# Expert phase: row stores moved onto the sync queue next to the expert loads, with the load/store order and the store semaphore's counting reworked

A Trainium2 kernel in raw Bass, reviewed for correctness before it was run.

## The reference

~~~python
import numpy as np
import jax
import jax.numpy as jnp
def _softmax(x, axis=-1):
    return jax.nn.softmax(x, axis=axis)
def _gelu(x):
    return jax.nn.gelu(x, approximate=True)
def _silu(x):
    return jax.nn.silu(x)
def _sigmoid(x):
    return jax.nn.sigmoid(x)
def _layernorm(x, axis=-1, eps=1e-05):
    m = jnp.mean(x, axis=axis, keepdims=True)
    v = jnp.var(x, axis=axis, keepdims=True)
    return (x - m) / jnp.sqrt(v + eps)
def _scatter_add(tgt, idx, src, axis=0):
    return tgt.at[idx].add(src)
def _segment_sum(src, seg, n):
    return jax.ops.segment_sum(src, seg, n)
kernel_name = 'mk_prb_d2_jaxref_r4_73667d'
def setup_inputs(seed: int=0):
    np.random.seed(seed)
    _w = jnp.asarray
    def _L0_attn_setup():
        import jax, jax.numpy as jnp
        import numpy as np
        EMB, HEADS = (256, 16)
        S = EMB // HEADS
        key = jax.random.key(seed)
        ks = jax.random.split(key, 7)
        b, t = (2, 512)
        sc = 0.02
        return {'x': jax.random.normal(ks[0], (b, t, EMB), jnp.float32), 'W_down': jax.random.normal(ks[1], (EMB, EMB), jnp.float32) * sc, 'tokeys': jax.random.normal(ks[2], (HEADS, S, S), jnp.float32) * sc, 'toqueries': jax.random.normal(ks[3], (HEADS, S, S), jnp.float32) * sc, 'tovalues': jax.random.normal(ks[4], (HEADS, S, S), jnp.float32) * sc, 'W_unify': jax.random.normal(ks[5], (EMB, EMB), jnp.float32) * sc, 'b_unify': jax.random.normal(ks[6], (EMB,), jnp.float32) * sc}
    _L0_attn_in = _L0_attn_setup()
    def _L0_ffn_setup():
        import jax, jax.numpy as jnp
        import numpy as np
        N_EXPERTS = 16
        TOPK = 2
        CAPACITY_FACTOR = 1.0
        EPS_GATE = 1e-06
        LN_EPS = 1e-05
        key = jax.random.key(seed)
        ks = jax.random.split(key, 8)
        B, S, D, F, E = (4, 512, 256, 1024, N_EXPERTS)
        Fp = F // E
        s = 0.02
        return {'x': jax.random.normal(ks[0], (B, S, D), dtype=jnp.float32), 'wg': s * jax.random.normal(ks[1], (D, E), dtype=jnp.float32), 'bg': jnp.zeros((E,), dtype=jnp.float32), 'w1': s * jax.random.normal(ks[2], (E, D, Fp), dtype=jnp.float32), 'b1': jnp.zeros((E, Fp), dtype=jnp.float32), 'w2': s * jax.random.normal(ks[3], (E, Fp, D), dtype=jnp.float32), 'b2': jnp.zeros((E, D), dtype=jnp.float32), 'gamma': jnp.ones((D,), dtype=jnp.float32), 'beta': jnp.zeros((D,), dtype=jnp.float32)}
    _L0_ffn_in = _L0_ffn_setup()
    def _L1_attn_setup():
        import jax, jax.numpy as jnp
        import numpy as np
        from jax import lax
        B, T, D, H, K = (4, 512, 256, 1024, 3)
        EPS = 1e-06
        def _rmsnorm(z, w):
            return z * lax.rsqrt(jnp.mean(z * z, axis=-1, keepdims=True) + EPS) * w
        key = jax.random.key(seed)
        ks = jax.random.split(key, 12)
        return {'x': jax.random.normal(ks[0], (B, T, D), jnp.float32), 'norm_w': jnp.ones((D,), jnp.float32), 'conv_w': jax.random.normal(ks[1], (D, 1, K), jnp.float32) * 0.1, 'conv_b': jax.random.normal(ks[2], (D,), jnp.float32) * 0.01, 'a': jnp.tanh(jax.random.normal(ks[3], (D,), jnp.float32)), 'b': jax.random.normal(ks[4], (D,), jnp.float32), 'mlp_norm_w': jnp.ones((D,), jnp.float32), 'w_gate': jax.random.normal(ks[5], (D, H), jnp.float32) * D ** (-0.5), 'b_gate': jnp.zeros((H,), jnp.float32), 'w_up': jax.random.normal(ks[6], (D, H), jnp.float32) * D ** (-0.5), 'b_up': jnp.zeros((H,), jnp.float32), 'w_down': jax.random.normal(ks[7], (H, D), jnp.float32) * H ** (-0.5), 'b_down': jnp.zeros((D,), jnp.float32)}
    _L1_attn_in = _L1_attn_setup()
    def _L1_ffn_setup():
        import jax, jax.numpy as jnp
        import numpy as np
        B, T, C, E, K, CAP, H = (8, 512, 256, 8, 2, 1024, 1024)
        key = jax.random.key(seed)
        ks = jax.random.split(key, 6)
        s = 0.02
        return {'x': jax.random.normal(ks[0], (B, T, C), jnp.float32), 'rw1': s * jax.random.normal(ks[1], (C, H), jnp.float32), 'rb1': jnp.zeros((H,), jnp.float32), 'rw2': s * jax.random.normal(ks[2], (H, E), jnp.float32), 'rb2': jnp.zeros((E,), jnp.float32), 'ew1': s * jax.random.normal(ks[3], (E, C, H), jnp.float32), 'eb1': jnp.zeros((E, H), jnp.float32), 'ew2': s * jax.random.normal(ks[4], (E, H, C), jnp.float32), 'eb2': jnp.zeros((E, C), jnp.float32)}
    _L1_ffn_in = _L1_ffn_setup()
    _d = {'L0_attn_x': _L0_attn_in['x'], 'L0_attn_W_down': _L0_attn_in['W_down'], 'L0_attn_tokeys': _L0_attn_in['tokeys'], 'L0_attn_toqueries': _L0_attn_in['toqueries'], 'L0_attn_tovalues': _L0_attn_in['tovalues'], 'L0_attn_W_unify': _L0_attn_in['W_unify'], 'L0_attn_b_unify': _L0_attn_in['b_unify'], 'L0_ffn_wg': _L0_ffn_in['wg'], 'L0_ffn_bg': _L0_ffn_in['bg'], 'L0_ffn_w1': _L0_ffn_in['w1'], 'L0_ffn_b1': _L0_ffn_in['b1'], 'L0_ffn_w2': _L0_ffn_in['w2'], 'L0_ffn_b2': _L0_ffn_in['b2'], 'L0_ffn_gamma': _L0_ffn_in['gamma'], 'L0_ffn_beta': _L0_ffn_in['beta'], 'L1_attn_norm_w': _L1_attn_in['norm_w'], 'L1_attn_conv_w': _L1_attn_in['conv_w'], 'L1_attn_conv_b': _L1_attn_in['conv_b'], 'L1_attn_a': _L1_attn_in['a'], 'L1_attn_b': _L1_attn_in['b'], 'L1_attn_mlp_norm_w': _L1_attn_in['mlp_norm_w'], 'L1_attn_w_gate': _L1_attn_in['w_gate'], 'L1_attn_b_gate': _L1_attn_in['b_gate'], 'L1_attn_w_up': _L1_attn_in['w_up'], 'L1_attn_b_up': _L1_attn_in['b_up'], 'L1_attn_w_down': _L1_attn_in['w_down'], 'L1_attn_b_down': _L1_attn_in['b_down'], 'L1_ffn_rw1': _L1_ffn_in['rw1'], 'L1_ffn_rb1': _L1_ffn_in['rb1'], 'L1_ffn_rw2': _L1_ffn_in['rw2'], 'L1_ffn_rb2': _L1_ffn_in['rb2'], 'L1_ffn_ew1': _L1_ffn_in['ew1'], 'L1_ffn_eb1': _L1_ffn_in['eb1'], 'L1_ffn_ew2': _L1_ffn_in['ew2'], 'L1_ffn_eb2': _L1_ffn_in['eb2']}
    _x0 = _d['L0_attn_x']
    _d['L0_attn_x'] = jax.random.normal(jax.random.fold_in(jax.random.key(seed), 1), (1, 4096, 256), dtype=_x0.dtype)
    del _x0
    return _d
def reference(L0_attn_x, L0_attn_W_down, L0_attn_tokeys, L0_attn_toqueries, L0_attn_tovalues, L0_attn_W_unify, L0_attn_b_unify, L0_ffn_wg, L0_ffn_bg, L0_ffn_w1, L0_ffn_b1, L0_ffn_w2, L0_ffn_b2, L0_ffn_gamma, L0_ffn_beta, L1_attn_norm_w, L1_attn_conv_w, L1_attn_conv_b, L1_attn_a, L1_attn_b, L1_attn_mlp_norm_w, L1_attn_w_gate, L1_attn_b_gate, L1_attn_w_up, L1_attn_b_up, L1_attn_w_down, L1_attn_b_down, L1_ffn_rw1, L1_ffn_rb1, L1_ffn_rw2, L1_ffn_rb2, L1_ffn_ew1, L1_ffn_eb1, L1_ffn_ew2, L1_ffn_eb2):
    def _L0_attn_ref(x, W_down, tokeys, toqueries, tovalues, W_unify, b_unify):
        import jax, jax.numpy as jnp
        import numpy as np
        EMB, HEADS = (256, 16)
        S = EMB // HEADS
        b, t, e = x.shape
        h, s = (HEADS, S)
        scale = s ** (-0.25)
        xd = (x @ W_down).reshape(b, t, h, s)
        keys = jnp.einsum('bthk,hik->bthi', xd, tokeys) * scale
        queries = jnp.einsum('bthk,hik->bthi', xd, toqueries) * scale
        values = jnp.einsum('bthk,hik->bthi', xd, tovalues)
        dot = jnp.einsum('bqhs,bkhs->bhqk', queries, keys)
        attn = jax.nn.softmax(dot, axis=-1)
        out = jnp.einsum('bhqk,bkhs->bqhs', attn, values).reshape(b, t, e)
        return out @ W_unify + b_unify
    def _L0_ffn_ref(x, wg, bg, w1, b1, w2, b2, gamma, beta):
        import jax, jax.numpy as jnp
        import numpy as np
        N_EXPERTS = 16
        TOPK = 2
        CAPACITY_FACTOR = 1.0
        EPS_GATE = 1e-06
        LN_EPS = 1e-05
        B, S, D = x.shape
        E = wg.shape[1]
        capacity = int(CAPACITY_FACTOR * B)
        scores = jax.nn.softmax(x @ wg + bg, axis=-1)
        _, top_i = jax.lax.top_k(scores, TOPK)
        mask = jax.nn.one_hot(top_i, E, dtype=scores.dtype).sum(-2)
        masked = scores * mask
        denom = masked.sum(0, keepdims=True) + EPS_GATE
        route = masked / denom * capacity
        route_e = jnp.transpose(route, (2, 0, 1))
        max_len = S // 2
        _, seq_ids = jax.lax.top_k(route_e, max_len)
        seq_ids = jnp.sort(seq_ids, axis=-1)
        b_idx = jnp.arange(B)[None, :, None]
        xg = x[b_idx, seq_ids]
        h = jnp.einsum('ebld,edf->eblf', xg, w1) + b1[:, None, None, :]
        h = jax.nn.gelu(h, approximate=False)
        out = jnp.einsum('eblf,efd->ebld', h, w2) + b2[:, None, None, :]
        outs = jnp.zeros_like(x).at[b_idx, seq_ids].add(out)
        z = x + outs
        mu = z.mean(-1, keepdims=True)
        var = ((z - mu) ** 2).mean(-1, keepdims=True)
        return (z - mu) / jnp.sqrt(var + LN_EPS) * gamma + beta
    def _L1_attn_ref(x, norm_w, conv_w, conv_b, a, b, mlp_norm_w, w_gate, b_gate, w_up, b_up, w_down, b_down):
        import jax, jax.numpy as jnp
        import numpy as np
        from jax import lax
        B, T, D, H, K = (4, 512, 256, 1024, 3)
        EPS = 1e-06
        def _rmsnorm(z, w):
            return z * lax.rsqrt(jnp.mean(z * z, axis=-1, keepdims=True) + EPS) * w
        y = _rmsnorm(x, norm_w)
        y_conv = lax.conv_general_dilated(y.transpose(0, 2, 1), conv_w, window_strides=(1,), padding=[(K // 2, K // 2)], dimension_numbers=('NCH', 'OIH', 'NCH'), feature_group_count=D) + conv_b[None, :, None]
        y_conv = y_conv.transpose(0, 2, 1)
        s = jnp.tanh(a)
        by = b * y
        def step(h, by_t):
            h = s * h + by_t
            return (h, h)
        _, y_ssm = lax.scan(step, jnp.zeros((x.shape[0], x.shape[2]), x.dtype), by.transpose(1, 0, 2))
        y_ssm = y_ssm.transpose(1, 0, 2)
        x = x + y_conv + y_ssm
        z = _rmsnorm(x, mlp_norm_w)
        h = jax.nn.silu(z @ w_gate + b_gate) * (z @ w_up + b_up)
        return x + h @ w_down + b_down
    def _L1_ffn_ref(x, rw1, rb1, rw2, rb2, ew1, eb1, ew2, eb2):
        import jax, jax.numpy as jnp
        import numpy as np
        B, T, C, E, K, CAP, H = (8, 512, 256, 8, 2, 1024, 1024)
        Bx, Tx, Cx = x.shape
        N = Bx * Tx
        logits = jax.nn.relu(x @ rw1 + rb1) @ rw2 + rb2
        vals, ids = jax.lax.top_k(logits, K)
        probs = jax.nn.softmax(vals, axis=-1)
        ids_f = ids.reshape(N * K)
        probs_f = probs.reshape(N * K)
        xr = jnp.repeat(x.reshape(N, Cx), K, axis=0)
        m = jax.nn.one_hot(ids_f, E, dtype=jnp.int32)
        pos = jnp.cumsum(m, axis=0) - 1
        pos_tok = jnp.take_along_axis(pos, ids_f[:, None], axis=1)[:, 0]
        keep = (pos_tok < CAP).astype(x.dtype)
        pos_c = jnp.clip(pos_tok, 0, CAP - 1)
        disp = jnp.zeros((E, CAP, Cx), x.dtype).at[ids_f, pos_c].add(xr * keep[:, None])
        h = jax.nn.relu(jnp.einsum('enc,ech->enh', disp, ew1) + eb1[:, None, :])
        eo = jnp.einsum('enh,ehc->enc', h, ew2) + eb2[:, None, :]
        y = eo[ids_f, pos_c] * (probs_f * keep)[:, None]
        return y.reshape(Bx, Tx, K, Cx).sum(axis=2)
    x = L0_attn_x
    xn = _layernorm(x, axis=-1)
    x = x + _L0_attn_ref(xn, L0_attn_W_down, L0_attn_tokeys, L0_attn_toqueries, L0_attn_tovalues, L0_attn_W_unify, L0_attn_b_unify) + _L0_ffn_ref(xn, L0_ffn_wg, L0_ffn_bg, L0_ffn_w1, L0_ffn_b1, L0_ffn_w2, L0_ffn_b2, L0_ffn_gamma, L0_ffn_beta)
    xn = _layernorm(x, axis=-1)
    x = x + _L1_attn_ref(xn, L1_attn_norm_w, L1_attn_conv_w, L1_attn_conv_b, L1_attn_a, L1_attn_b, L1_attn_mlp_norm_w, L1_attn_w_gate, L1_attn_b_gate, L1_attn_w_up, L1_attn_b_up, L1_attn_w_down, L1_attn_b_down) + _L1_ffn_ref(xn, L1_ffn_rw1, L1_ffn_rb1, L1_ffn_rw2, L1_ffn_rb2, L1_ffn_ew1, L1_ffn_eb1, L1_ffn_ew2, L1_ffn_eb2)
    return x
_drawn_inputs = setup_inputs
def setup_inputs(seed=0):
    import zlib
    import numpy as np
    out = dict(_drawn_inputs(seed))
    spreads = {'L0_ffn_bg': (0.0, 0.1),
     'L0_ffn_b1': (0.0, 0.578),
     'L0_ffn_b2': (0.0, 0.1),
     'L0_ffn_gamma': (1.0, 0.2),
     'L0_ffn_beta': (0.0, 0.1),
     'L1_attn_norm_w': (1.0, 0.2),
     'L1_attn_mlp_norm_w': (1.0, 0.2),
     'L1_attn_b_gate': (0.0, 0.378),
     'L1_attn_b_up': (0.0, 0.416),
     'L1_attn_b_down': (0.0, 0.347),
     'L1_ffn_rb1': (0.0, 0.468),
     'L1_ffn_rb2': (0.0, 0.1),
     'L1_ffn_eb1': (0.0, 0.8),
     'L1_ffn_eb2': (0.0, 0.555)}
    factors = {'L0_attn_W_down': 8.0,
     'L0_attn_tokeys': 8.0,
     'L0_attn_toqueries': 8.0,
     'L0_attn_tovalues': 8.0,
     'L0_attn_W_unify': 8.0,
     'L0_attn_b_unify': 5.113,
     'L1_attn_conv_b': 8.0,
     'L1_ffn_rw1': 3.063,
     'L1_ffn_rw2': 2.759,
     'L1_ffn_ew1': 3.222}
    for name, (base, spread) in spreads.items():
        noise = np.random.default_rng([zlib.crc32(name.encode()), seed]).standard_normal(out[name].shape)
        drawn = base * np.exp(spread * noise) if base else spread * noise
        out[name] = jnp.asarray(drawn.astype(out[name].dtype))
    for name, factor in factors.items():
        out[name] = (out[name] * factor).astype(out[name].dtype)
    return out
~~~

## The kernel before

This version passed the check below.

Parts that the change does not touch are left out, as marked.

~~~python
from contextlib import ExitStack
import concourse.bass as bass
from concourse import mybir
F32 = mybir.dt.float32
F32R = mybir.dt.float32r
BF16 = mybir.dt.bfloat16
I32 = mybir.dt.int32
U32 = mybir.dt.uint32
ALU = mybir.AluOpType
ACT = mybir.ActivationFunctionType
AX = mybir.AxisListType
P = 128
T = 4096
C = 256
KC = C // P
NT = T // P
CH = 512
NCH = T // CH
TC = CH // P
HEADS = 16
D = C // HEADS
LN_EPS = 1e-5
# ... lines 23 to 26 left out
CAP = 1024
HID = 1024
MH = HID // P
# ... lines 30 to 39 left out
class Phase:
# ... lines 41 to 46 left out
    def sb(self, name, shape, dt=F32):
        return self.stack.enter_context(self.nc.sbuf_tensor(f"{self.name}_{name}", shape, dt))
    def ps(self, name, shape=(P, CH), dt=F32):
        return self.stack.enter_context(self.nc.psum_tensor(f"{self.name}_{name}_sums", list(shape), dt))
    def sem(self, name):
        return self.stack.enter_context(self.nc.semaphore(f"{self.name}_{name}"))
    def block(self):
        return self.stack.enter_context(self.nc.Block())
def front_phase(nc, x, w_down, head_weights, wg, bg, consts, CST, X, XN, XNT, V, SC, q_scratch, k_scratch):
    with Phase(nc, "front") as ph:
        WD = ph.sb("w_down", [P, KC, C])
        WG = ph.sb("w_gate", [P, KC, E0])
        BG = ph.sb("b_gate", [P, E0])
        HW = ph.sb("head_weights", [P, 3, KC, D])
        BLK = ph.sb("block_diagonal", [P, 3 * KC, P])
        BD = ph.sb("block_diagonal_t", [P, 3 * KC, P])
        STATS = ph.sb("stats", [P, TC, 6])
        MV = ph.sb("mean_var", [P, TC, 2])
        VAR = ph.sb("variance", [P, TC])
        STD = ph.sb("deviation", [P, TC])
        RSTD = ph.sb("rstd", [P, TC])
        XG = [ph.sb(f"xn_chunk{k}", [P, TC, C]) for k in range(2)]
        XT = [ph.sb(f"xn_t_chunk{k}", [P, KC, CH]) for k in range(2)]
        XD = ph.sb("x_down_t", [P, KC, CH])
        HI = [ph.sb(f"high{k}", [P, 4, CH], F32R) for k in range(2)]
        LO = [ph.sb(f"low{k}", [P, 4, CH], F32R) for k in range(2)]
        TP = [ph.ps(f"transposed{k}") for k in range(KC)]
        XDP = [ph.ps(f"x_down{k}") for k in range(KC)]
        QKP = [ph.ps(f"queries_keys{k}") for k in range(2)]
        VP = ph.ps("values")
        GP = ph.ps("gate")
# ... lines 78 to 104 left out
        def _(sp):
# ... lines 106 to 109 left out
            sp.dma_start(WG[:, :, :], wg.rearrange("(k p) n -> p k n", p=P)).then_inc(w_in, 16)
            sp.dma_start(BG[:, :], bg.rearrange("(a n) -> a n", a=1).to_broadcast([P, E0])).then_inc(w_in, 16)
            with sp.Fori(0, NCH // 2) as i:
                for k in range(2):
                    n = 2 * i + k
                    sp.wait_ge(xg_ready, (n + 1) * TC)
                    sp.dma_start(XN[:, bass.ds(n * TC, TC), :], XG[k][:, :, :]).then_inc(stored[k], 16)
                    sp.wait_ge(xt_ready, (n + 2) * KC)
                    sp.dma_start(XNT[:, :, bass.ds(n * CH, CH)], XT[k][:, :, :]).then_inc(stored[k], 16)
                    sp.wait_ge(lo_done, (n + 1) * 4 + 2)
                    for m in range(KC):
# ... lines 121 to 124 left out
            for k in range(2):
                sp.wait_ge(stored[k], 32 * (NCH // 2) + 16)
                sp.wait_ge(parts_out[k], 128 * (NCH // 2) + 16)
        @block.gpsimd
# ... lines 129 to 182 left out
        def _(act):
# ... lines 184 to 192 left out
            with act.Fori(0, NCH // 2) as i:
                for k in range(2):
                    n = 2 * i + k
                    act.wait_ge(var_ready, n + 1)
                    nc.scalar.activation(STD[:, :], VAR[:, :], ACT.Sqrt).then_inc(std_ready, 1)
                    act.wait_ge(stored[k], 32 * i + 16)
                    for m in range(KC):
                        act.wait_ge(t_ready, n * KC + m + 1)
# ... lines 201 to 213 left out
        def _(dve):
# ... lines 215 to 225 left out
            with dve.Fori(0, NCH // 2) as i:
                link.start(i * 8)
                for k in range(2):
# ... lines 229 to 240 left out
                    link(nc.vector.reciprocal(RSTD[:, :], STD[:, :]))
                    dve.wait_ge(stored[k], 32 * i + 16)
                    for j in range(TC):
                        nc.vector.tensor_scalar(XG[k][:, j, :], X[:, bass.ds(n * TC + j, 1), :].rearrange("p a c -> p (a c)"),
# ... lines 245 to 295 left out
def select_phase(nc, CST, SC, MASKT):
    BITS = 30
    with Phase(nc, "select") as ph:
        shape = [P, E0, NT]
        FIRST, SECOND, EQ, REST, ROUTE, GE = (ph.sb(n, shape) for n in ("first", "second", "eq", "rest", "route", "ge"))
        BEST1, BEST2, INDEX, TOK = (ph.sb(n, [P, NT]) for n in ("best1", "best2", "index", "token"))
        CUR, CAND, BIT, TAKE = (ph.sb(n, [P, E0], I32) for n in ("threshold", "candidate", "bit", "take"))
        COUNT, NEED = ph.sb("count", [P, E0]), ph.sb("need", [P, E0])
        MASK = ph.sb("mask", shape, BF16)
        LARGE = ph.sb("large", shape, I32)
        IDB = ph.sb("ident_bf16", [P, P], BF16)
        TOTALS = ph.ps("totals")
        MT = [ph.ps(f"mask_t{k}", dt=BF16) for k in range(2)]
# ... lines 309 to 387 left out
def ffn0_phase(nc, w1, b1, w2, b2, gamma, beta, b_unify, CST, MASKT, X, XN, XNT):
    MF = F0 // P
    with Phase(nc, "ffn0") as ph:
# ... lines 391 to 394 left out
        ROWS = ph.sb("gamma_beta_bias", [P, 3, C])
        EXPB = ph.sb("expand_bf16", [E0, MF, P], BF16)
        MC = [ph.sb(f"mask_chunk{k}", [E0, CH]) for k in range(2)]
        MCB = [ph.sb(f"mask_chunk_bf16_{k}", [E0, CH], BF16) for k in range(2)]
        G = [ph.sb(f"gelu{k}", [P, CH]) for k in range(2)]
        GM = ph.sb("masked", [P, MF, CH])
        Z = ph.sb("z", [P, TC, C])
        STATS, MV = ph.sb("stats", [P, TC, 6]), ph.sb("mean_var", [P, TC, 2])
        VAR, STD, RSTD = (ph.sb(n, [P, TC]) for n in ("variance", "deviation", "rstd"))
        HP = [ph.ps(f"hidden{k}") for k in range(2)]
        MP = [ph.ps(f"mask{k}") for k in range(2)]
        OP = [ph.ps(f"out{k}") for k in range(2)]
# ... lines 407 to 415 left out
        def _(sp):
            for k in range(KC):
                sp.dma_start(W1[:, k, :].rearrange("p (e f) -> p e f", e=E0),
                             w1[:, k * P:(k + 1) * P, :].rearrange("e p f -> p e f")).then_inc(w_in, 16)
            sp.dma_start(W2[:, :, :], w2.rearrange("(m a) f n -> (a f) m n", m=MF)).then_inc(w_in, 16)
            sp.dma_start(B1[:, :], b1.rearrange("(m a) f -> (a f) m", m=MF),
                         allow_slow_non_contiguous=True).then_inc(w_in, 16)
            sp.dma_start(B2[:, :], b2).then_inc(w_in, 16)
            for n, row in enumerate((gamma, beta, b_unify)):
                sp.dma_start(ROWS[:, n, :], row.rearrange("(a n) -> a n", a=1).to_broadcast([P, C])).then_inc(w_in, 16)
            sp.wait_ge(w_in, 8 * 16)
        @block.gpsimd
        def _(pool):
            with pool.Fori(0, NCH // 2) as i:
                for k in range(2):
                    n = 2 * i + k
                    pool.wait_ge(out_used, n + 1)
                    for chunk in (MC[k], MCB[k]):
                        nc.gpsimd.tensor_copy(chunk[:, :], MASKT[:, bass.ds(n * CH, CH)]).then_inc(mc_ready, 1)
        @block.tensor
        def _(pe):
            pe.wait_ge(w_in, 8 * 16)
            pe.wait_ge(exp_ready, 1)
            with pe.Fori(0, NCH // 2) as i:
                for k in range(2):
                    n = 2 * i + k
                    pe.wait_ge(mc_ready, 2 * (n + 1))
                    for m in range(MF):
# ... lines 444 to 449 left out
                        nc.tensor.matmul(MP[m % 2][:, :], EXPB[:, m, :], MCB[k][:, :],
                                         start=True, stop=True).then_inc(m_ready, 1)
                    pe.wait_ge(gm_done, (n + 1) * MF + 2)
                    pe.wait_ge(out_used, n + 2)
# ... lines 454 to 517 left out
def attention_phase(nc, q_scratch, k_scratch, V, ATT, CST, H=HEADS):
    NCH, NU, NA, NB = T // CH, T // CH, (CH // P) * (T // CH), 3
    R = 2 * NCH
    with Phase(nc, "attention") as ph:
        sb, ps, sem = ph.sb, ph.ps, ph.sem
        QOP = [sb(f"q_operand{b}", [P, T], F32R) for b in range(2)]
        KOP = [sb(f"k_operand{b}", [P, T], F32R) for b in range(2)]
        PR = sb("probs", [P, 8, CH])
        VH = [sb(f"v_head{b}", [P, NT, 32]) for b in range(2)]
        O4 = [sb(f"o_parts{b}", [P, CH]) for b in range(2)]
        MPART = [sb(f"max_parts{b}", [P, 4, 8]) for b in range(2)]
        M4 = sb("row_max", [P, 4])
        MSPLIT = sb("neg_max_split", [P, 4, 2], F32R)
        MROW = [sb(f"neg_max_row{b}", [2, CH], F32R) for b in range(2)]
        RDEN = sb("recip_den", [P, 4])
        ST = [ps(f"scores_t{b}", [P, CH]) for b in range(NB)]
        SA = [ps(f"scores_q{b}", [P, CH]) for b in range(NB)]
        OP = ps("o_psum", [P, CH])
        MISC = ps("misc_psum", [P, CH])
# ... lines 537 to 554 left out
        NI, LOAD = H // 2, 7 * 16
        APART = 2 * R * NA
        def load_head(sp, h, b):
            q, k = QOP[b][:, :].bitcast(F32), KOP[b][:, :].bitcast(F32)
            for row, part_q, part_k in ((0, 1, 0), (D, 0, 0), (2 * D, 0, 1)):
                sp.dma_start(q[row:row + D, :], q_scratch[part_q, bass.ds(h * D, D), :]).then_inc(loaded[b], 16)
                sp.dma_start(k[row:row + D, :], k_scratch[part_k, bass.ds(h * D, D), :]).then_inc(loaded[b], 16)
            sp.dma_start(q[48:50, :], k[50:52, :]).then_inc(loaded[b], 16)
        def load_max_rows(sp, b, c, row, count):
            sp.wait_ge(mrow_copied, count)
# ... lines 565 to 567 left out
        def _(sp):
# ... lines 569 to 581 left out
            for b in range(2):
                sp.wait_ge(loaded[b], LOAD * (NI + 1 - b))
                sp.wait_ge(mrow_loaded[b], 16 * (NI * NCH + 1 - b))
        @block.gpsimd
        def _(pool):
# ... lines 587 to 592 left out
            for n, (where, value) in enumerate(fills):
                if n:
                    pool.wait_ge(ones_set, n)
                nc.gpsimd.memset(where, value).then_inc(ones_set, 1)
            def stage(h, b):
                nc.gpsimd.tensor_copy(VH[b][:, :, 0:D], V[:, :, bass.ds(h * D, D)]).then_inc(vh_ready[b], 1)
            pool.wait_ge(ones_set, 10)
            stage(0, 0)
# ... lines 601 to 608 left out
        def _(pe):
            def max_scores(r, a, count):
# ... lines 611 to 613 left out
                nc.tensor.matmul(SA[buffer][:, :], QOP[b][:, c * CH + qt * P:c * CH + (qt + 1) * P],
                                 KOP[b][:, k * CH:(k + 1) * CH],
                                 start=True, stop=True).then_inc(sa_ready, 1)
            def score_tile(r, kt, count):
                b, c, buffer = r // NCH, r % NCH, (r * NT + kt) % NB
                pe.wait_ge(exp_done, count + (r * NT + kt < (R * NT) % NB))
                nc.tensor.matmul(ST[buffer][:, :], KOP[b][:, kt * P:(kt + 1) * P],
                                 QOP[b][:, c * CH:(c + 1) * CH], start=True, stop=True).then_inc(st_ready, 1)
            def pv_unit(b, u, exps):
                pe.wait_ge(exp_done, exps)
# ... lines 624 to 637 left out
            def sum_parts(par, copies, rows_out):
                pe.wait_ge(o_copied, copies)
                pe.wait_ge(mrow_copied, rows_out)
                for j in range(4):
                    mm = nc.tensor.matmul(MISC[:, j * 32:j * 32 + D + 1], O4[par][:, j * P:(j + 1) * P],
                                          CST[:, SUMCOL:SUMCOL + D + 1], start=True, stop=True)
                mm.then_inc(sel_ready, 1)
            pe.wait_ge(loaded[0], LOAD)
            for a in range(NA):
                max_scores(0, a, a + 1)
# ... lines 648 to 653 left out
            with pe.Fori(0, NI) as i:
                for r in range(R):
                    b = r // NCH
                    if r == NCH - 2:
                        pe.wait_ge(loaded[1], (i + 1) * LOAD)
                    if r == R - 2:
                        pe.wait_ge(loaded[0], (i + 2) * LOAD)
                    if r % NCH == 0:
                        pe.wait_ge(vh_ready[b], i + 1)
                    for u in range(NU):
# ... lines 664 to 672 left out
                        if u == 0:
                            pe.wait_ge(o_copied, i * R + r + 1)
                        pv_unit(b, u, i * (R * NT) + r * NT + 4 * u + 4 + NB)
                        if u == 1:
# ... lines 677 to 681 left out
        def _(act):
            act.sem_inc(exp_done, NB)
            def copy_parts(par, units):
                act.wait_ge(pv_done, units)
                nc.scalar.copy(O4[par][:, :], OP[:, :]).then_inc(o_copied, 1)
            def copy_max_rows(row, count):
                act.wait_ge(mt_ready, count)
# ... lines 689 to 745 left out
def unify_phase(nc, w_unify, norm_w, CST, ATT, X, XN1, XT1, YT, DISP):
    with Phase(nc, "unify") as ph:
        WU = ph.sb("w_unify", [P, KC, C])
        NW = ph.sb("norm_w", [P, KC])
        AC = ph.sb("attention_chunk", [P, TC, C])
        AT = ph.sb("attention_t", [P, KC, CH])
        XG = ph.sb("xn_chunk", [P, TC, C])
        YG = ph.sb("y_chunk", [P, TC, C])
        STATS, MV = ph.sb("stats", [P, TC, 6]), ph.sb("mean_var", [P, TC, 2])
        VAR, STD, RSTD, MS, RMS, RRMS = (ph.sb(n, [P, TC]) for n in
                                         ("variance", "deviation", "rstd", "mean_square", "rms", "recip_rms"))
        ZERO = ph.sb("zero", [P, 1024])
        TP = [ph.ps(f"transposed{k}") for k in range(KC)]
        UP = [ph.ps(f"unified{k}") for k in range(2)]
        NP = [ph.ps(f"norm_transposed{k}") for k in range(2 * KC)]
# ... lines 761 to 768 left out
        def _(sp):
# ... lines 770 to 774 left out
            for n in range(rows.shape[0]):
                sp.dma_start(rows[n], ZERO[:, :]).then_inc(cleared, 16)
            sp.wait_ge(cleared, 16 * rows.shape[0])
        @block.gpsimd
        def _(pool):
            nc.gpsimd.memset(ZERO[:, :], 0.0).then_inc(zero_set, 1)
            pool.wait_ge(zero_set, 1)
            nc.gpsimd.memset(YT[:, :, 0:1], 0.0)
            pool.wait_ge(w_in, 32)
            nc.gpsimd.memset(YT[:, :, T + 1:T + 2], 0.0).then_inc(zero_set, 1)
            with pool.Fori(0, NCH) as n:
                pool.wait_ge(at_ready, (n + 1) * KC)
# ... lines 787 to 791 left out
                pool.wait_ge(xg_ready, n + 1)
                nc.gpsimd.tensor_copy(XN1[:, bass.ds(n * TC, TC), :], XG[:, :, :]).then_inc(xn_kept, 1)
        @block.tensor
        def _(pe):
# ... lines 796 to 880 left out
def router_phase(nc, rw1, rb1, rw2, rb2, conv_w, conv_b, a, b, CST, XT1, YT, X2T, LG):
    with Phase(nc, "router") as ph:
# ... lines 883 to 886 left out
        CW = ph.sb("conv_w", [P, KC, 3])
        CB, AV, BV, S = (ph.sb(n, [P, KC]) for n in ("conv_b", "a", "b", "decay"))
        RH = ph.sb("hidden", [P, MH, CH])
        HP = [ph.ps(f"hidden{k}") for k in range(3)]
        LP = [ph.ps(f"logits{k}") for k in range(2)]
# ... lines 892 to 896 left out
        NW_IN = 8 * 16
        @block.sync
        def _(sp):
            sp.dma_start(W1[:, :, :], rw1.rearrange("(k p) n -> p k n", p=P)).then_inc(w_in, 16)
            sp.dma_start(W2[:, :, :], rw2.rearrange("(m p) e -> p m e", p=P)).then_inc(w_in, 16)
            sp.dma_start(B1[:, :], rb1.rearrange("(m p) -> p m", p=P), allow_slow_non_contiguous=True).then_inc(w_in, 16)
            sp.dma_start(B2[:, :], rb2.rearrange("(o e) -> o e", o=1).to_broadcast([P, E1])).then_inc(w_in, 16)
            sp.dma_start(CW[:, :, :], conv_w.rearrange("(k p) o w -> p k (o w)", p=P)).then_inc(w_in, 16)
            for dst, src in ((CB, conv_b), (AV, a), (BV, b)):
# ... lines 906 to 908 left out
        def _(pe):
            pe.wait_ge(w_in, NW_IN)
            with pe.Fori(0, NCH) as n:
# ... lines 912 to 919 left out
                for j in range(TC):
                    for m in range(MH):
                        mm = nc.tensor.matmul(LP[0][:, j * E1:(j + 1) * E1], RH[:, m, j * P:(j + 1) * P], W2[:, m, :],
                                              start=(m == 0), stop=(m == MH - 1))
                mm.then_inc(l_ready, 1)
        @block.scalar
        def _(act):
# ... lines 927 to 929 left out
            with act.Fori(0, NCH) as n:
                for m in range(MH):
                    act.wait_ge(h_ready, n * MH + m + 1)
                    act.wait_ge(l_copied, n + 1)
                    nc.scalar.activation(RH[:, m, :], HP[m % 3][:, :], ACT.Relu, bias=B1[:, m:m + 1]).then_inc(r_done, 1)
                act.wait_ge(l_ready, n + 1)
                nc.scalar.copy(LG[:, :, bass.ds(n * TC, TC)].rearrange("p e t -> p t e"),
                               LP[0][:, 0:TC * E1].rearrange("p (t e) -> p t e", e=E1)).then_inc(l_copied, 1)
        @block.vector
        def _(dve):
# ... lines 940 to 943 left out
            for k in range(KC):
                x2, y = X2T[:, k, :], YT[:, k, :]
                link(nc.vector.tensor_scalar(x2, y[:, 1:T + 1], BV[:, k:k + 1], None, ALU.mult))
                link(nc.vector.tensor_tensor_scan(x2, S[:, k:k + 1].to_broadcast([P, T]), x2, 0.0, ALU.mult, ALU.add))
                for w in range(3):
                    link(nc.vector.scalar_tensor_tensor(x2, y[:, w:w + T], CW[:, k, w:w + 1], x2, ALU.mult, ALU.add))
                link(nc.vector.scalar_tensor_tensor(x2, XT1[:, k, :], CB[:, k:k + 1], x2, ALU.add, ALU.add))
            dve.wait_ge(l_copied, NCH + 1)
            link(nc.vector.tensor_tensor(LG[:, :, :], LG[:, :, :], B2[:, :].unsqueeze(2).to_broadcast([P, E1, NT]),
                                         ALU.add))
def dispatch_phase(nc, CST, LG, SLOTS, WEIGHTS):
    with Phase(nc, "dispatch") as ph:
        shape = [P, E1, NT]
        FIRST, SECOND, EQ, REST, MASK, RANK = (ph.sb(n, shape) for n in ("first", "second", "eq", "rest", "mask", "rank"))
        BEST1, BEST2, INDEX, POS, BASE, FULL, PROB = (ph.sb(n, [P, NT]) for n in
                                                      ("best1", "best2", "index", "pos", "base", "full", "prob"))
        ranks = Ranks(ph, E1)
        diff_ready, exp_ready, dchain = ph.sem("difference_ready"), ph.sem("exp_ready"), ph.sem("vector_chain")
        block = ph.block()
        iota = CST[:, IOTA:IOTA + E1 * NT].rearrange("p (e t) -> p e t", t=NT)
        @block.scalar
        def _(act):
# ... lines 966 to 971 left out
        def _(dve):
            link = Chain(dve, dchain)
            top_two(nc, link, CST, LG, E1, -3.0e38, (FIRST, SECOND, EQ, REST, BEST1, BEST2, INDEX))
            link(nc.vector.tensor_tensor(PROB[:, :], BEST2[:, :], BEST1[:, :], ALU.subtract))
            dve.sem_inc(diff_ready, 1)
# ... lines 977 to 997 left out
def z_phase(nc, mlp_norm_w, CST, X2T, ZT):
    with Phase(nc, "z") as ph:
        NW = ph.sb("norm_w", [P, KC])
        EPS = ph.sb("eps", [P, 1])
        SQ = [ph.sb(f"squares{k}", [P, KC, CH]) for k in range(2)]
        RMS = [ph.sb(f"rms{k}", [P, CH]) for k in range(2)]
        SP_ = [ph.ps(f"sums{k}") for k in range(2)]
# ... lines 1005 to 1010 left out
        def _(sp):
            sp.dma_start(NW[:, :], mlp_norm_w.rearrange("(k p) -> p k", p=P), allow_slow_non_contiguous=True)\
                .then_inc(w_in, 16)
            sp.wait_ge(w_in, 16)
        @block.gpsimd
        def _(pool):
            nc.gpsimd.memset(EPS[:, :], 1e-6).then_inc(eps_set, 1)
            with pool.Fori(0, NCH // 2) as i:
                for k in range(2):
                    pool.wait_ge(z_done, 2 * i + k + 1)
                    xs = X2T[:, :, bass.ds((2 * i + k) * CH, CH)]
                    nc.gpsimd.tensor_tensor(SQ[k][:, :, :], xs, xs, ALU.mult).then_inc(sq_ready, 1)
        @block.tensor
        def _(pe):
# ... lines 1025 to 1055 left out
def mlp_phase(nc, w_gate, b_gate, w_up, b_up, w_down, b_down, CST, ZT, X2T, X, XN1, SLOTS, DISP):
    with Phase(nc, "mlp") as ph:
        WG, WU = ph.sb("w_gate", [P, KC, HID]), ph.sb("w_up", [P, KC, HID])
        WD = ph.sb("w_down", [P, MH, C])
        BG, BU = ph.sb("b_gate", [P, MH]), ph.sb("b_up", [P, MH])
        BD = ph.sb("b_down", [P, C])
        XC = [ph.sb(f"x2_chunk{k}", [P, KC, CH]) for k in range(2)]
        G = [ph.sb(f"silu{k}", [P, CH]) for k in range(2)]
        H = ph.sb("hidden", [P, MH, CH])
        GP = [ph.ps(f"gate{k}") for k in range(2)]
        UP = [ph.ps(f"up{k}") for k in range(2)]
        OP = [ph.ps(f"out{k}") for k in range(2)]
# ... lines 1068 to 1073 left out
        NW_IN = 6 * 16
        @block.sync
        def _(sp):
# ... lines 1077 to 1079 left out
            for dst, src in ((BG, b_gate), (BU, b_up)):
                sp.dma_start(dst[:, :], src.rearrange("(m p) -> p m", p=P), allow_slow_non_contiguous=True)\
                    .then_inc(w_in, 16)
            sp.dma_start(BD[:, :], b_down.rearrange("(a n) -> a n", a=1).to_broadcast([P, C])).then_inc(w_in, 16)
            with sp.Fori(0, NCH // 2) as i:
                for k in range(2):
                    sp.wait_ge(o_used, 2 * i + k + 1)
                    sp.dma_start(XC[k][:, :, :], X2T[:, :, bass.ds((2 * i + k) * CH, CH)]).then_inc(xc_in[k], 16)
        @block.gpsimd
        def _(pool):
            for t in range(NT):
                for k in range(2):
                    pool.indirect_dma_start(DISP, bass.IndirectOffsetOnAxis(ap=SLOTS[:, k, t:t + 1], axis=0),
                                            XN1[:, t, :], None, bounds_check=E1 * CAP - 1, oob_is_err=False)\
                        .then_inc(scattered, 16)
            pool.wait_ge(scattered, 2 * NT * 16)
        @block.tensor
        def _(pe):
            pe.wait_ge(w_in, NW_IN)
            with pe.Fori(0, NCH // 2) as i:
                for k in range(2):
# ... lines 1101 to 1111 left out
                    for j in range(TC):
# ... lines 1113 to 1116 left out
                        for q in range(KC):
                            mm = nc.tensor.matmul(o[:, q * P:(q + 1) * P], XC[k][:, q, j * P:(j + 1) * P],
                                                  CST[:, IDENT:IDENT + P], start=False, stop=True,
                                                  skip_group_check=True)
                        mm.then_inc(o_ready, 1)
        @block.scalar
# ... lines 1123 to 1133 left out
        def _(dve):
# ... lines 1135 to 1138 left out
            with dve.Fori(0, NCH // 2) as i:
                link.start(i * 4)
                for k in range(2):
# ... lines 1142 to 1150 left out
                        ins = nc.vector.tensor_tensor(two, OP[h][:, :].rearrange("p (a c) -> p a c", a=2), two, ALU.add)
                    link(ins)
                    dve.sem_inc(o_used, 1)
                    xs = X[:, bass.ds(n * TC, TC), :]
                    link(nc.vector.tensor_tensor(xs, xs, BD[:, :].unsqueeze(1).to_broadcast([P, TC, C]), ALU.add))
def expert_phase(nc, ew1, eb1, ew2, eb2, CST, DISP, EOUT):
    NS = CAP // P
    with Phase(nc, "experts") as ph:
        W1 = [ph.sb(f"w1_{k}", [P, KC, HID]) for k in range(2)]
        W2 = [ph.sb(f"w2_{k}", [P, MH, C]) for k in range(2)]
        B1 = [ph.sb(f"b1_{k}", [P, MH]) for k in range(2)]
        B2 = [ph.sb(f"b2_{k}", [P, C]) for k in range(2)]
        R = [ph.sb(f"rows{k}", [P, NS, C]) for k in range(2)]
        RT = ph.sb("rows_t", [P, KC, CH])
        H = ph.sb("hidden", [P, MH, CH])
        O = [ph.sb(f"out{k}", [P, TC, C]) for k in range(2)]
        TP = [ph.ps(f"transposed{k}") for k in range(KC)]
        HP = [ph.ps(f"hidden{k}") for k in range(2)]
        OP = [ph.ps(f"out{k}") for k in range(2)]
        loaded = [ph.sem(f"expert_in{k}") for k in range(2)]
        stored = [ph.sem(f"out_stored{k}") for k in range(2)]
        t_ready, rt_ready, h_ready, r_done, o_ready, o_copied = (ph.sem(n) for n in
                                                                 ("transposed_ready", "rows_t_ready", "hidden_ready",
                                                                  "relu_done", "out_ready", "out_copied"))
        block = ph.block()
        @block.sync
        def _(sp):
            with sp.Fori(0, E1 // 2) as i:
                for k in range(2):
                    e = 2 * i + k
                    sp.wait_ge(o_copied, e * 4 + 6)
                    sp.dma_start(W1[k][:, :, :], ew1.rearrange("e (k p) n -> p e k n", p=P)[:, bass.ds(e, 1)]
                                 .rearrange("p e k n -> p (e k) n")).then_inc(loaded[k], 16)
                    sp.dma_start(W2[k][:, :, :], ew2.rearrange("e (m p) n -> p e m n", p=P)[:, bass.ds(e, 1)]
                                 .rearrange("p e m n -> p (e m) n")).then_inc(loaded[k], 16)
                    sp.dma_start(B1[k][:, :], eb1.rearrange("e (m p) -> p e m", p=P)[:, bass.ds(e, 1)]
                                 .rearrange("p e m -> p (e m)"), allow_slow_non_contiguous=True).then_inc(loaded[k], 16)
                    sp.dma_start(B2[k][:, :], eb2[bass.ds(e, 1), :].to_broadcast([P, C])).then_inc(loaded[k], 16)
                    sp.dma_start(R[k][:, :, :], DISP.rearrange("(n p) c -> p n c", p=P)[:, bass.ds(e * NS, NS), :])\
                        .then_inc(loaded[k], 16)
        @block.gpsimd
        def _(pool):
            rows = EOUT.rearrange("(n p) c -> p n c", p=P)
            with pool.Fori(0, E1) as e:
                for h in range(2):
                    pool.wait_ge(o_copied, e * 4 + 2 * h + 2 + 10)
                    pool.dma_start(rows[:, bass.ds(e * NS + h * TC, TC), :], O[h][:, :, :]).then_inc(stored[h], 16)
            for h in range(2):
                pool.wait_ge(stored[h], E1 * 16)
        @block.tensor
        def _(pe):
            ident = CST[:, IDENT:IDENT + P]
            with pe.Fori(0, E1 // 2) as i:
                for k in range(2):
                    pe.wait_ge(loaded[k], (i + 1) * 80)
                    for h in range(2):
                        g = 4 * i + 2 * k + h
                        pe.wait_ge(rt_ready, (g + 1) * KC)
                        for m in range(KC):
                            for j in range(TC):
                                mm = nc.tensor.transpose(TP[m][:, j * P:(j + 1) * P],
                                                         R[k][:, h * TC + j, m * P:(m + 1) * P], ident)
                            mm.then_inc(t_ready, 1)
                        pe.wait_ge(rt_ready, (g + 2) * KC)
                        for m in range(MH):
                            pe.wait_ge(r_done, g * MH + m + 1)
                            for q in range(KC):
                                mm = nc.tensor.matmul(HP[m % 2][:, :], W1[k][:, q, m * P:(m + 1) * P], RT[:, q, :],
                                                      start=(q == 0), stop=(q == KC - 1))
                            mm.then_inc(h_ready, 1)
                        pe.wait_ge(r_done, (g + 1) * MH + 2)
                        for j in range(TC):
                            if j % 2 == 0:
                                pe.wait_ge(o_copied, g * 2 + j // 2 + 9)
                            for m in range(MH):
                                mm = nc.tensor.matmul(OP[j // 2][:, j % 2 * C:(j % 2 + 1) * C],
                                                      H[:, m, j * P:(j + 1) * P], W2[k][:, m, :], start=(m == 0),
                                                      stop=(m == MH - 1))
                            if j % 2:
                                mm.then_inc(o_ready, 1)
        @block.scalar
        def _(act):
            act.sem_inc(rt_ready, KC)
            act.sem_inc(r_done, 2)
            with act.Fori(0, E1 // 2) as i:
                for k in range(2):
                    act.wait_ge(loaded[k], (i + 1) * 80)
                    for h in range(2):
                        g = 4 * i + 2 * k + h
                        for m in range(KC):
                            act.wait_ge(t_ready, g * KC + m + 1)
                            nc.scalar.copy(RT[:, m, :], TP[m][:, :]).then_inc(rt_ready, 1)
                        for m in range(MH):
                            act.wait_ge(h_ready, g * MH + m + 1)
                            act.wait_ge(o_copied, g * 2 + 10)
                            nc.scalar.activation(H[:, m, :], HP[m % 2][:, :], ACT.Relu, bias=B1[k][:, m:m + 1])\
                                .then_inc(r_done, 1)
        @block.vector
        def _(dve):
            dve.sem_inc(o_copied, 10)
            with dve.Fori(0, E1 // 2) as i:
                for k in range(2):
                    dve.wait_ge(loaded[k], (i + 1) * 80)
                    for h in range(2):
                        g = 4 * i + 2 * k + h
                        for a in range(2):
                            dve.wait_ge(stored[h], (2 * i + k) * 16)
                            dve.wait_ge(o_ready, g * 2 + a + 1)
                            nc.vector.tensor_tensor(O[h][:, 2 * a:2 * a + 2, :],
                                                    OP[a][:, :].rearrange("p (a c) -> p a c", a=2),
                                                    B2[k][:, :].unsqueeze(1).to_broadcast([P, 2, C]), ALU.add)\
                                .then_inc(o_copied, 1)
def combine_phase(nc, SLOTS, WEIGHTS, EOUT, X, out):
    NR = 4
    with Phase(nc, "combine") as ph:
        G = [ph.sb(f"rows{k}", [P, 2, C]) for k in range(NR)]
        gathered = [ph.sem(f"rows_in{k}") for k in range(NR)]
        added, first, stored = ph.sem("rows_added"), ph.sem("first_added"), ph.sem("out_stored")
        block = ph.block()
        @block.gpsimd
        def _(pool):
            for t in range(NT):
                if t >= NR:
                    pool.wait_ge(added, t - NR + 1)
                for k in range(2):
                    pool.indirect_dma_start(G[t % NR][:, k, :], None, EOUT,
                                            bass.IndirectOffsetOnAxis(ap=SLOTS[:, 2 + k, t:t + 1], axis=0),
                                            bounds_check=E1 * CAP - 1, oob_is_err=False).then_inc(gathered[t % NR], 16)
        @block.vector
        def _(dve):
            for t in range(NT):
                dve.wait_ge(gathered[t % NR], 32 * (t // NR + 1))
                for k in range(2):
                    ins = nc.vector.scalar_tensor_tensor(X[:, t, :], G[t % NR][:, k, :], WEIGHTS[:, k, t:t + 1],
# ... lines 1285 to 1290 left out
        def _(sp):
            rows = out.rearrange("a (n p) c -> p (a n) c", p=P)
            for n in range(NCH):
                sp.wait_ge(added, (n + 1) * TC)
                sp.dma_start(rows[:, n * TC:(n + 1) * TC, :], X[:, n * TC:(n + 1) * TC, :]).then_inc(stored, 16)
            sp.wait_ge(stored, NCH * 16)
def build(nc, ins, out):
    with ExitStack() as whole:
        def sb(name, shape, dt=F32, stack=whole, side="left"):
            return stack.enter_context(nc.sbuf_tensor(name, shape, dt, side=side))
        q_scratch = nc.dram_tensor("q_scratch", (2, C, T), F32).ap()
        k_scratch = nc.dram_tensor("k_scratch", (2, C, T), F32).ap()
        DISP = nc.dram_tensor("expert_rows", (E1 * CAP, C), F32).ap()
        EOUT = nc.dram_tensor("expert_out", (E1 * CAP, C), F32).ap()
        L0, L1 = (lambda name: ins["L0_" + name]), (lambda name: ins["L1_" + name])
        CST = sb("constants", [P, CONSTS])
        X = sb("residual", [P, NT, C])
        V = sb("values", [P, NT, C])
        with ExitStack() as stack:
            XN = sb("xn", [P, NT, C], stack=stack)
            XNT = sb("xn_t", [P, KC, T], stack=stack)
            SC = sb("gate_scores", [P, E0, NT], stack=stack)
# ... lines 1313 to 1315 left out
            MASKT = sb("expert_mask_t", [E0, T], BF16, stack=stack)
# ... lines 1317 to 1319 left out
        LG = sb("router_logits", [P, E1, NT])
        SLOTS = sb("slots", [P, 4, NT], I32)
        WEIGHTS = sb("expert_weights", [P, 2, NT])
        XN1 = V
        with ExitStack() as left:
            with ExitStack() as right, ExitStack() as top:
                with ExitStack() as attention:
                    ATT = sb("attention", [P, 1 + HEADS * NCH, TC * D], stack=attention, side="right")
                    attention_phase(nc, q_scratch, k_scratch, V, ATT, CST)
                    XT1 = sb("xn1_t", [P, KC, T], stack=left)
                    YT = sb("y_t", [P, KC, T + 2], stack=top)
                    unify_phase(nc, L0("attn_W_unify"), L1("attn_norm_w"), CST, ATT, X, XN1, XT1, YT, DISP)
                X2T = sb("x2_t", [P, KC, T], stack=right, side="right")
                router_phase(nc, L1("ffn_rw1"), L1("ffn_rb1"), L1("ffn_rw2"), L1("ffn_rb2"), L1("attn_conv_w"),
# ... lines 1334 to 1336 left out
                ZT = XT1
                z_phase(nc, L1("attn_mlp_norm_w"), CST, X2T, ZT)
                mlp_phase(nc, L1("attn_w_gate"), L1("attn_b_gate"), L1("attn_w_up"), L1("attn_b_up"),
                          L1("attn_w_down"), L1("attn_b_down"), CST, ZT, X2T, X, XN1, SLOTS, DISP)
        expert_phase(nc, L1("ffn_ew1"), L1("ffn_eb1"), L1("ffn_ew2"), L1("ffn_eb2"), CST, DISP, EOUT)
        combine_phase(nc, SLOTS, WEIGHTS, EOUT, X, out)
def constants():
    import numpy as np
# ... lines 1345 to 1356 left out
def kernel(**inputs):
# ... lines 1358 to 1364 left out
    ins = {name[3:]: nc.dram_tensor(name, a.shape, mybir.dt.from_np(a.dtype), kind="ExternalInput").ap()
           for name, a in arrays.items()}
    out = nc.dram_tensor("out_0", (1, T, C), F32, kind="ExternalOutput").ap()
# ... lines 1368 to 1371 left out
~~~

## The change

The expert phase should issue all of its DMAs from the sync engine, so that the output stores use the hardware descriptor path and the gpsimd queue is not needed in this phase. The first two experts are loaded up front. After that, each trip stores expert e and then loads expert e + 2 into the buffers that expert e has released, and the last two stores follow the loop. The `stored` semaphores start with a credit of 16, so the vector engine's wait has the same form on every trip.

~~~diff
--- before.py
+++ after.py
@@ -1174,30 +1174,33 @@
                                                                   "relu_done", "out_ready", "out_copied"))
         block = ph.block()
         @block.sync
         def _(sp):
-            with sp.Fori(0, E1 // 2) as i:
-                for k in range(2):
-                    e = 2 * i + k
-                    sp.wait_ge(o_copied, e * 4 + 6)
-                    sp.dma_start(W1[k][:, :, :], ew1.rearrange("e (k p) n -> p e k n", p=P)[:, bass.ds(e, 1)]
-                                 .rearrange("p e k n -> p (e k) n")).then_inc(loaded[k], 16)
-                    sp.dma_start(W2[k][:, :, :], ew2.rearrange("e (m p) n -> p e m n", p=P)[:, bass.ds(e, 1)]
-                                 .rearrange("p e m n -> p (e m) n")).then_inc(loaded[k], 16)
-                    sp.dma_start(B1[k][:, :], eb1.rearrange("e (m p) -> p e m", p=P)[:, bass.ds(e, 1)]
-                                 .rearrange("p e m -> p (e m)"), allow_slow_non_contiguous=True).then_inc(loaded[k], 16)
-                    sp.dma_start(B2[k][:, :], eb2[bass.ds(e, 1), :].to_broadcast([P, C])).then_inc(loaded[k], 16)
-                    sp.dma_start(R[k][:, :, :], DISP.rearrange("(n p) c -> p n c", p=P)[:, bass.ds(e * NS, NS), :])\
-                        .then_inc(loaded[k], 16)
-        @block.gpsimd
-        def _(pool):
             rows = EOUT.rearrange("(n p) c -> p n c", p=P)
-            with pool.Fori(0, E1) as e:
+            def load(e, k):
+                sp.dma_start(W1[k][:, :, :], ew1.rearrange("e (k p) n -> p e k n", p=P)[:, bass.ds(e, 1)]
+                             .rearrange("p e k n -> p (e k) n")).then_inc(loaded[k], 16)
+                sp.dma_start(W2[k][:, :, :], ew2.rearrange("e (m p) n -> p e m n", p=P)[:, bass.ds(e, 1)]
+                             .rearrange("p e m n -> p (e m) n")).then_inc(loaded[k], 16)
+                sp.dma_start(B1[k][:, :], eb1.rearrange("e (m p) -> p e m", p=P)[:, bass.ds(e, 1)]
+                             .rearrange("p e m -> p (e m)"), allow_slow_non_contiguous=True).then_inc(loaded[k], 16)
+                sp.dma_start(B2[k][:, :], eb2[bass.ds(e, 1), :].to_broadcast([P, C])).then_inc(loaded[k], 16)
+                sp.dma_start(R[k][:, :, :], DISP.rearrange("(n p) c -> p n c", p=P)[:, bass.ds(e * NS, NS), :])\
+                    .then_inc(loaded[k], 16)
+            def store(e):
                 for h in range(2):
-                    pool.wait_ge(o_copied, e * 4 + 2 * h + 2 + 10)
-                    pool.dma_start(rows[:, bass.ds(e * NS + h * TC, TC), :], O[h][:, :, :]).then_inc(stored[h], 16)
+                    sp.wait_ge(o_copied, e * 4 + 2 * h + 12)
+                    sp.dma_start(rows[:, bass.ds(e * NS + h * TC, TC), :], O[h][:, :, :]).then_inc(stored[h], 16)
+            for k in range(2):
+                load(k, k)
+            with sp.Fori(0, E1 // 2 - 1) as i:
+                for k in range(2):
+                    store(2 * i + k)
+                    load(2 * i + k + 2, k)
+            for k in range(2):
+                store(E1 - 2 + k)
             for h in range(2):
-                pool.wait_ge(stored[h], E1 * 16)
+                sp.wait_ge(stored[h], (E1 + 1) * 16)
         @block.tensor
         def _(pe):
             ident = CST[:, IDENT:IDENT + P]
             with pe.Fori(0, E1 // 2) as i:
@@ -1231,8 +1234,10 @@
         @block.scalar
         def _(act):
             act.sem_inc(rt_ready, KC)
             act.sem_inc(r_done, 2)
+            for h in range(2):
+                act.sem_inc(stored[h], 16)
             with act.Fori(0, E1 // 2) as i:
                 for k in range(2):
                     act.wait_ge(loaded[k], (i + 1) * 80)
                     for h in range(2):
@@ -1253,9 +1258,9 @@
                     dve.wait_ge(loaded[k], (i + 1) * 80)
                     for h in range(2):
                         g = 4 * i + 2 * k + h
                         for a in range(2):
-                            dve.wait_ge(stored[h], (2 * i + k) * 16)
+                            dve.wait_ge(stored[h], (2 * i + k + 1) * 16)
                             dve.wait_ge(o_ready, g * 2 + a + 1)
                             nc.vector.tensor_tensor(O[h][:, 2 * a:2 * a + 2, :],
                                                     OP[a][:, :].rearrange("p (a c) -> p a c", a=2),
                                                     B2[k][:, :].unsqueeze(1).to_broadcast([P, 2, C]), ALU.add)\
~~~

## The check

The check is the build for the chip, then a run in the instruction-level simulator with its race detector on. The run must end, and the outputs must be finite and agree with the reference within bounds. The ways it can end:

A. it passes
B. a data race: two accesses to the same memory (SBUF, PSUM or DRAM) that nothing orders, a PSUM bank conflict among them
C. a semaphore race: a wait that different increments can meet, or an increment or clear that is not ordered with a wait and can change what the wait sees
D. deadlock or hang: instructions wait on each other for ever, whether the build finds the cycle, the simulator stops, or the run times out
E. NaN or inf turns up in an output or on the way
F. wrong values: finite, but they differ from the reference by more than the check allows
G. a read of memory that was never written or still holds another tile's data, or an access out of bounds
H. the build refuses the kernel: no space, an operand or instruction that the hardware rules do not allow, or a check of the builder such as low-precision accumulation
I. the chip stops the program with an error

## The review, before the run

Constants: `E1` = 8, `NS` = 8, `TC` = 4. `o_copied` starts at 10 and gains 4 per expert.

**Release of the input buffers (highest risk).** The old load of expert e' waited for `e * 4 + 6`, which for e' = e + 2 is 4e + 14. The new load has no wait of its own. It follows `store(e)` on the same queue, and the h = 1 wait there is `e * 4 + 2 * h + 12` = 4e + 14. The threshold is therefore unchanged.
- That value means 10 + 4(e + 1), so every DVE add of expert e has completed.
- Each add waits on `o_ready`, which follows PE's reads of `W2[k]`. Those follow `r_done` (ACT's reads of `B1[k]`), and the transposes and first matmuls (`R[k]`, `W1[k]`) come earlier on PE. `B2[k]` is read by the adds themselves.

**First loads without a wait.** `load(0, 0)` and `load(1, 1)` fill both halves of every pair once. The old waits (6 and 10) were met by `dve.sem_inc(o_copied, 10)` alone and protected nothing in this phase. The mlp, router and ffn0 phases also open with sync loads into reused SBUF, so the boundary between blocks already carries that order. `DISP` is complete, because mlp ends with `pool.wait_ge(scattered, 2 * NT * 16)`.

**Output buffers and `stored`.** ACT adds 16 to each `stored[h]` before its loop.
- At e = 0 DVE waits for 16. Store 0 cannot contribute, since it needs `o_copied` ≥ 12 + 2h, which needs the adds behind that wait.
- At expert e the wait is 16(e + 1): the credit plus e stores. Store e cannot be issued before the adds behind that wait, so exactly the required increments exist.
- Only one store per semaphore is in flight, so partial DMA increments from two transfers cannot mix.
- ACT's credit is ordered before the first DMA increment through DVE's wait, the add, `o_copied` and the sync wait.
- The Trainium skill's page "DMA: Bandwidth & Descriptors" advises a dedicated DMA semaphore that is zero at first use, so the credit is the place that deserves the least trust. The front phase already waits for `32 * i + 16` and finally `32 * (NCH // 2) + 16` on its own `stored[k]`, where the DMAs supply only 32 per trip. That offset convention passed the check.

**Trip counts.** The loop runs 3 trips: stores 0 to 5, loads 2 to 7. The tail stores 6 and 7. That makes 8 loads and 8 stores per half. Each `stored[h]` ends at 16 + 128 = 144, which is the final `(E1 + 1) * 16`. Each `loaded[k]` receives 4 × 80 = 320, matching `(i + 1) * 80` at i = 3.

**Deadlock.** `store(e)` needs only experts up to e. Expert e + 1 is already loaded, and expert e + 2 needs a load queued right behind `store(e)`. DVE's wait for expert e + 1 needs stores through e, which sync issues before it blocks on `store(e + 1)`. The order is 0, 1, 2 and so on, with no back edge. PE's and ACT's `o_copied` waits are unchanged.

**Addresses.** The largest loaded expert is 2·2 + 1 + 2 = 7. The last `EOUT` row block is 7·8 + 4, length 4, ending at 64. Integer arguments to `bass.ds` already occur in `stage(0, 0)`. The `(e k)` and `(e m)` merges have e of size 1.

**Descriptor path.** The stores are plain fp32 copies without cast or accumulate, which that page allows from sync. The descriptor count is far below its 65,535 limit per engine.

**After the phase.** Sync waits for all stores before the block ends, and combine's gathers from `EOUT` start in the next block. Earlier phases hand data over between engines in the same way, and several blocks have no gpsimd part.

**Numerics, PSUM, uninitialised reads.** No compute instruction, bank or tile size changes.

Remaining doubt: register pressure from 14 dynamic DMAs in one sync loop body, though front's sync loop issues 20. The detector's view of a mixed ACT and DMA semaphore is the other.

Chances: A 92%, B 2%, C 2%, D 1%, E 0.3%, F 0.7%, G 0.5%, H 1%, I 0.5%.

Forecast: A.

## The result

The version passed the check.

## Which parts matter

Each of these was run through the same check:

- the change without its part at lines 1235 to 1235 (from `with act.Fori(0, E1 // 2) as i:`) of the kernel before: deadlocked ("DeadlockException: Deadlock detected! / simulate(): machine quiescent with 14 timeline(s) still parked — deadlock: /   core 0 I-14117: parked on DeviceAcquire { device: Engine { engine: PE, component: WAIT_STAGE }, role: OTHER, parts: DeviceParts { mask: 65535, mode: 0 } }")
- the change without its part at lines 1257 to 1257 (from `dve.wait_ge(stored[h], (2 * i + k) * 16)`) of the kernel before: failed with a data race ("RaceCondition: Single-core race (core 0) / WRITE(experts_out0) without proper synchronization with prior op READ(experts_out0) that updates experts_out_stored0 to 32, but this WRITE only waited on experts_out_stored0 >= 16. The prior op is SDMA packets on HWDGE queue of SP (qSPDynamicHW) engines 0,1,2,3,4,5,6,7,8,9,10,11,12,13,14,15 (#394 on engine 0). / Prior Instruction I-13876 :  SP DMACopy out=[dt.float32@expert_out_set:R[SP_tmp_13874][[256, 128], [32768, 4], [1, 256]], R64[SP_bcreg1_lo:SP_bcreg1_hi]] in=[dt.float32@experts_out0_set:[[1024, 128], [25")

## Why

**Input buffers.** `load(2 * i + k + 2, k)` refills the buffers that expert e = 2i + k used, and it carries no wait. It sits on the sync queue behind `store(2 * i + k)`, whose second wait is `sp.wait_ge(o_copied, e * 4 + 2 * h + 12)` at h = 1, or 4e + 14. `o_copied` starts at 10 and gains 4 per expert, so this value means that every add of expert e is done. The removed wait for expert e + 2 was (e + 2)·4 + 6, the same number.

Those adds follow `o_ready`, so PE has finished with `R[k]`, `W1[k]` and `W2[k]`. ACT's reads of `B1[k]` end before it, through `pe.wait_ge(r_done, (g + 1) * MH + 2)`. The adds themselves are the readers of `B2[k]`. Putting the load ahead of the store would drop this protection (not run).

**Output buffers and the credit.** Two pieces must move together: ACT's `act.sem_inc(stored[h], 16)` and DVE's `dve.wait_ge(stored[h], (2 * i + k + 1) * 16)`. The runs with one of them left out show what each does.

- Without the credit the kernel deadlocks. In code order, DVE's first wait on `stored[0]`, for 16, stands before its first add. Sync's `store(0)` stands behind a wait for `o_copied` ≥ 12, which is 10 plus two adds. DVE waits for that store's increment, and sync waits for DVE's adds. The printed message names an instruction parked on PE's wait stage. Counting suggests that PE is held downstream: at g = 1, ACT needs `o_copied` ≥ 12, and PE then needs `r_done`. The printed text does not name PE's semaphore, so that step is derived.
- With the credit but the old DVE wait, the run ends in a race. Expert 0's store raises `stored[0]` from 16 to 32. Expert 1's add into `O[0]` waits for only (0 + 1)·16 = 16, which the credit alone meets. The message states the same: the write waited for 16, and the read that it needed raises the count to 32.

With both in place, expert e waits for 16(e + 1), the credit plus e stores. Every earlier store from `O[h]` has then landed. At most one store per half is in flight, since the next one needs adds that wait for it.

**End of phase.** The stores give 8·16 = 128 per half, and the credit makes 144 = `(E1 + 1) * 16`. Had the old `E1 * 16` stayed, the credit would have stood in for the last store, and the block could have closed with it in flight (not run).

**Progress on one queue.** Stores and loads now share sync. `store(e)` needs only experts up to e, and expert e + 1 has been issued before it. DVE's wait for expert e + 1 needs stores through e, which sync issues before it blocks on `store(e + 1)`. No wait points forward. Two preloads plus six loads in the loop cover 0 to 7; six stores in the loop plus two after it cover the same range.

**First loads.** `load(0, 0)` and `load(1, 1)` start with no wait. The old thresholds there, 6 and 10, were met by DVE's opening increment. The passing run reported no race on these loads, and no wait in this block orders them against earlier phases, so that order must come from the block boundary.

**Not settled.** The credit and the "+ 1" cancel: with both removed and the final wait at `E1 * 16`, the counts would again be sufficient (not run). The runs show that neither may be missing alone, not that the pair is needed. They say nothing of the gain in time.

## On a chip

The Trainium skill's page "DMA: Bandwidth & Descriptors" says that a DMA semaphore is to be dedicated and must stand at zero at its first DMA use, while here ACT has already put 16 on `stored[h]`. The simulator accepts it, and the front phase's `stored[k]` waits use the same offset, but nothing shown tells how a chip treats it.

## The review in hindsight

The forecast was right. The deciding step was the trip count on `stored`: "Store 0 cannot contribute, since it needs `o_copied` ≥ 12 + 2h, which needs the adds behind that wait." That sentence describes the cycle that appears when the credit is removed. "At expert e the wait is 16(e + 1): the credit plus e stores" is the count whose loss gives the race in the other run.

The step that closed the missing load wait was also sound: it showed that the removed threshold, 4e + 14, equals the wait inside `store(e)` on the same queue.

One thing went unsaid: the credit and the larger wait cancel each other, so DVE's protection per expert is exactly that of the earlier version. That would have settled the count at once. It does not touch the question of a nonzero start at the first DMA use, for which the review turned to the front phase.

## What to carry to other kernels

When a semaphore gets a starting credit, raise every wait on it by the same amount, the final drain included. If DMAs increment that semaphore, first ask whether the credit can be left out, since the rule under On a chip speaks against it. Here the raised wait without the credit deadlocked, by the counts at DVE's first wait on `stored[0]`, and the credit without the raised wait left a write unordered with the store that reads the buffer. When a wait disappears because other work moved onto its queue, find the earlier wait on that queue that should now do its job, and compare the semaphore and the two thresholds as numbers.
